# A change to a kernel

A Trainium2 kernel in raw Bass. Each change is traced through the code before it is run; then its result is given, and at the end why.

## The inputs

From the reference program:

~~~python
kernel_name = 'mk_macaron_d1_jaxref_r8_79d78f'
~~~

The reference program's inputs, by name, type and shape:

~~~text
L0_attn_x: float32 [8, 512, 128]
L0_attn_w1_w: float32 [128, 128]
L0_attn_w1_b: float32 [128]
L0_attn_v1_w: float32 [128, 128]
L0_attn_v1_b: float32 [128]
L0_attn_w2_w: float32 [128, 128]
L0_attn_w2_b: float32 [128]
L0_attn_conv_w: float32 [128, 1, 3]
L0_attn_A: float32 [64, 64]
L0_attn_Bm: float32 [64, 128]
L0_attn_Cm: float32 [128, 64]
L0_attn_ln1_g: float32 [128]
L0_attn_ln1_b: float32 [128]
L0_attn_ln2_g: float32 [128]
L0_attn_ln2_b: float32 [128]
L0_attn_ff1_w: float32 [256, 128]
L0_attn_ff1_b: float32 [256]
L0_attn_ff2_w: float32 [128, 256]
L0_attn_ff2_b: float32 [128]
L0_ffn_gate_w: float32 [128, 8]
L0_ffn_gate_b: float32 [8]
L0_ffn_w1: float32 [8, 128, 512]
L0_ffn_b1: float32 [8, 512]
L0_ffn_w2: float32 [8, 512, 128]
L0_ffn_b2: float32 [8, 128]
L0_ffn_ws1: float32 [128, 512]
L0_ffn_bs1: float32 [512]
L0_ffn_ws2: float32 [512, 128]
L0_ffn_bs2: float32 [128]
~~~

## The kernel

This version passes the check below. Parts that the changes do not touch are left out, as marked.

~~~python
from contextlib import ExitStack
import numpy as np
import concourse.bass as bass
from concourse import mybir
F32 = mybir.dt.float32
F32R = mybir.dt.float32r
I32 = mybir.dt.int32
ALU = mybir.AluOpType
ACT = mybir.ActivationFunctionType
AX = mybir.AxisListType
P = 128
TW = 512
SUB = TW // P
BW = 256
SB = BW // P
# ... lines 16 to 19 left out
def macaron_kernel(nc, x, w1_w, w1_b, v1_w, v1_b, w2_w, w2_b, conv_w, A, Bm, Cm, ln1_g, ln1_b, ln2_g, ln2_b,
                   ff1_w, ff1_b, ff2_w, ff2_b, gate_w, gate_b, ew1, eb1, ew2, eb2, sw1, sb1, sw2, sb2, out):
    NB, TS, D = x.shape
    E, _, HID = ew1.shape
    HC = HID // P
    WC = HC * P
    NT = NB * TS // TW
    NS = NT * SUB
    HS = NS // 2
    NST = A.shape[0]
    HB = NT // 2
    HALF_BLOCKS = (2 * HS * P - E) // BW + E
    NBLK = 2 * HALF_BLOCKS
# ... lines 33 to 47 left out
    xs_dram = nc.dram_tensor("sorted_x_dram", (NBLK * BW, D), F32).ap()
    ys_dram = nc.dram_tensor("sorted_y_dram", (NBLK * BW, D), F32).ap()
    with ExitStack() as ctx:
        def sb(name, shape, dt=F32, scope=ctx):
            return scope.enter_context(nc.sbuf_tensor(name, shape, dt))
        def sem(name):
            return ctx.enter_context(nc.semaphore(name))
        x_tok = sb("x_tok", [P, NS, D])
        W = sb("W", [P, E + 1, 4, WC], F32R)
        GB = sb("GB", [P, 2, HS, D])
# ... lines 58 to 64 stand in the diff
        ve = sb("ve", [P, NS])
        rstd = sb("rstd", [P, NS])
        ident = sb("ident", [P, P])
        before = sb("before", [P, P])
        ones = sb("ones", [P, P])
        rows = sb("rows", [P, P])
        colv = sb("colv", [P, n_rows])
        cw = sb("cw", [P, 3])
        zrow = sb("zrow", [P, D])
        gb = sb("gb", [P, E])
# ... lines 75 to 89 stand in the diff
        pw = sb("pw", [P, 2, P])
        with ExitStack() as phase:
            w1r = sb("w1r", [P, 2, 2, WC], F32R, phase)
            w2r = sb("w2r", [P, 2, 2, WC], F32R, phase)
# ... lines 94 to 105 stand in the diff
            nrm = sb("nrm", [P, 2, SUB, P], F32, phase)
# ... lines 107 to 116 stand in the diff
        TX, TY = T
        def col(name, k=0):
            return colv[:, cols[name] + k:cols[name] + k + 1]
        s_x = [sem(f"x{h}_loaded") for h in range(2)]
        s_wst = [sem(f"expert_weights{u}_loaded") for u in range(2)]
        s_whi = sem("expert_weights_hi")
        s_wlo = sem("expert_weights_lo")
        s_zrow = sem("rows_zeroed")
        s_bord = sem("borders_zeroed")
        s_ld = sem("constants_loaded")
        s_zero = sem("constants_zeroed")
        s_abd = sem("A_blocks_loaded")
        s_id = sem("ident_ready")
        s_wT = sem("weights_transposed")
        s_wc = sem("weights_ready")
        s_pp = sem("power_squared")
        s_pw = sem("power_ready")
        s_out = sem("out_stored")
        s_own = sem("held")
        s_chain = sem("vector_chain")
        chain = [0]
        def link(ins):
            chain[0] += 1
            ins.then_inc(s_chain, 1)
            nc.vector.wait_ge(s_chain, chain[0])
        def count(ins):
            chain[0] += 1
            ins.then_inc(s_chain, 1)
        def need(eng, s, v):
            if not isinstance(v, int) or v > 0:
                eng.wait_ge(s, v)
        def hold(eng, s, v):
            if not isinstance(v, int) or v > 0:
                eng.wait_ge(s, v)
                eng.sem_inc(s_own, 1)
        def pairs(eng, body):
            body(0)
            with eng.Fori(1, NT // 2) as j:
                body(j)
        def pipeline(eng, n, step):
            for b in (-1, 0, 1):
                step(b, b % 2)
            inner = (n - 3) // 2
            with eng.Fori(1, 1 + inner) as j:
                for u in range(2):
                    step(j * 2 + u, u)
            for b in range(2 + 2 * inner, n + 2):
# ... lines 164 to 175 stand in the diff
        G = {n: sem(f"attn_{n}") for n in GN}
        KN = ["nrm", "nrmT", "hT", "f1", "ge", "f2", "oe", "oT", "xr", "xd"]
        K = {n: sem(f"ff_{n}") for n in KN}
        def slot(t):
            return bass.ds(t * SUB, SUB)
        def tile(t):
            return bass.ds(t * TW, TW)
        def ln(src, lo=0, hi=None):
# ... lines 184 to 192 stand in the diff
            count(TT(lnt[:, 1, r], stats[:, r, 1], stats[:, r, 4], ALU.subtract))
            link(TT(lnt[:, 2, r], stats[:, r, 2], stats[:, r, 5], ALU.add))
            count(TS(mean[:, r], lnt[:, 0, r], 0.5, None, ALU.mult))
            count(TT(lnt[:, 3, r], lnt[:, 1, r], lnt[:, 1, r], ALU.mult))
            link(TS(lnt[:, 4, r], lnt[:, 2, r], 1.0 / D, EPS, ALU.mult, ALU.add))
            link(STT(ve[:, r], lnt[:, 3, r], 0.25, lnt[:, 4, r], ALU.mult, ALU.add))
            y0, sq, vy = lnt[:, 0, r], lnt[:, 1, r], lnt[:, 2, r]
            link(TS(y0.bitcast(I32), ve[:, r].bitcast(I32), -0.5, RSQRT_SEED, ALU.mult, ALU.add))
            steps = 4
            for i in range(steps):
                link(TT(sq, y0, y0, ALU.mult))
                link(STT(vy, sq, -0.5, ve[:, r], ALU.mult, ALU.mult))
                link(STT(rstd[:, r] if i == steps - 1 else y0, vy, 1.5, y0, ALU.add, ALU.mult))
        def normalise(dst, src, t, done):
            for s in range(SUB):
                i = t * SUB + s
                ins = nc.vector.tensor_scalar(dst[:, s, :], src[:, i, :], mean[:, bass.ds(i, 1)],
                                              rstd[:, bass.ds(i, 1)], ALU.subtract, ALU.mult)
            ins.then_inc(done, 1)
        def transpose_tile(bank, src, done):
            for s in range(SUB):
                ins = nc.tensor.transpose(bank[:, s * P:(s + 1) * P], src(s), ident[:])
            ins.then_inc(done, 1)
        NE = E + 1
        def scattered(sp, f, h):
            sp.wait_ge(FS[f][f"sc{h}"], 16 * 2 * HS)
# ... lines 219 to 227 stand in the diff
                    lo += 1
                with sp.Fori(lo // 2, hi // 2) as j:
                    for u in range(2):
# ... lines 231 to 265 stand in the diff
            pool.wait_ge(S["sc1"], 16 * 2 * HS)
            gather(0)
            gather(1)
        def routed_act(f, S, shared, n):
            act = nc.scalar
            def step(b, u):
                v = 1 - u
                if exists(b + 1, n):
                    need(act, S["up"], b * HC if isinstance(b, int) else b * HC)
                    if shared:
                        hold(act, s_whi, 1)
                        nc.scalar.activation(xbhi[:, v], xfT[:, bass.ds((b + 1) * BW, BW)],
                                             ACT.Copy).then_inc(S["xhi"], 1)
                    else:
                        act.wait_ge(S["TX"], b + 2)
                        nc.scalar.activation(xbhi[:, v], TX[:, 0:BW], ACT.Copy).then_inc(S["xhi"], 1)
                if exists(b, n):
                    need(act, S["split"], b - 1)
                    e = None if shared else act.value_load(eid[0:1, bass.ds(b, 1)], min_val=1, max_val=E)
                    for c in range(HC):
                        hold(act, S["up"], b * HC + c + 1)
                        bias = col("b1", c) if shared else colv[:, bass.ds(e * HC + (cols["b1"] + c), 1)]
                        nc.scalar.activation(hf[:, u, c], H[c][:, 0:BW], ACT.Gelu, bias=bias).then_inc(S["gelu"], 1)
                if exists(b - 2, n) and not shared:
                    act.wait_ge(S["TY"], b - 1)
                    if not (isinstance(b, int) and b - 4 < 0):
                        act.wait_ge(S[f"st{u}"], st_count(b, u))
                    nc.scalar.activation(yo[:, u], TY[:, 0:BW], ACT.Copy).then_inc(S["yo"], 1)
                if exists(b - 1, n):
                    need(act, S["TY"], b - 2)
                    hold(act, S["y"], b)
                    if shared:
                        bias = col("b2")
                    else:
# ... lines 300 to 305 stand in the diff
                                  yo[:, u].rearrange("p (s d) -> p s d", d=D)).then_inc(S[f"st{u}"], 16)
            pipeline(act, n, step)
        def st_count(b, u):
            return 16 * ((b - 4) // 2 + 1) if isinstance(b, int) else (b - (2 + u)) * 8
        def routed_dve(f, S, shared, n):
            dve = nc.vector
            TT = nc.vector.tensor_tensor
            def step(b, u):
                v = 1 - u
                if exists(b + 1, n):
                    if not shared:
                        e = dve.value_load(eid[0:1, bass.ds(b + 1, 1)], min_val=1, max_val=E)
                        need(dve, S["up"], b * HC)
                        nc.vector.tensor_copy(w1r[:, v].rearrange("p a w -> p (a w)"),
                                              W[:, e, 0:2].rearrange("p a w -> p (a w)").bitcast(F32)
                                              ).then_inc(S["w1"], 1)
                    else:
                        need(dve, S["up"], b * HC)
                    dve.wait_ge(S["xhi"], b + 2)
# ... lines 325 to 337 stand in the diff
                    dve.wait_ge(S["TY"], b - 1)
                    xs = x_tok[:, bass.ds((b - 2) * SB, SB), :]
                    nc.vector.scalar_tensor_tensor(xs, TY[:, 0:BW].rearrange("p (s d) -> p s d", d=D), 0.5, xs,
                                                   ALU.mult, ALU.add).then_inc(S["yo"], 1)
                if exists(b, n):
                    dve.wait_ge(S["hhi"], b + 1)
                    TT(hlo[:, u], hf[:, u], hhi[:, u].bitcast(F32), ALU.subtract).then_inc(S["split"], 1)
            pipeline(dve, n, step)
        def routed_pe(f, S, shared, n):
            pe = nc.tensor
            MM = nc.tensor.matmul
            def step(b, u):
                v = 1 - u
                if exists(b + 1, n) and not shared:
                    pe.wait_ge(S[f"in{v}"], 16 * ((b + 1) // 2 + 1) if isinstance(b, int) else (b + (3 - v)) * 8)
                    need(pe, S["xlo"], b + 1)
                    for s in range(SB):
                        ins = nc.tensor.transpose(TX[:, s * P:(s + 1) * P], xin[:, v, s, :], ident[:])
                    ins.then_inc(S["TX"], 1)
                if exists(b, n):
                    whi, wlo = (W[:, 0, 0], W[:, 0, 1]) if shared else (w1r[:, u, 0], w1r[:, u, 1])
                    pe.wait_ge(S["xlo"], b + 1)
                    if not shared:
                        pe.wait_ge(S["w1"], b + 1)
                    for c in range(HC):
# ... lines 363 to 366 left out
                        MM(H[c][:, 0:BW], wlo[:, ws], xbhi[:, u], start=False, stop=True).then_inc(S["up"], 1)
                if exists(b - 2, n):
                    pe.wait_ge(S["yT"], b - 1)
                    need(pe, S["yo"], b - 2)
                    for s in range(SB):
                        ins = nc.tensor.transpose(TY[:, s * P:(s + 1) * P], yT[:, u, s * P:(s + 1) * P], ident[:])
                    ins.then_inc(S["TY"], 1)
                if exists(b - 1, n):
                    whi, wlo = (W[:, 0, 2], W[:, 0, 3]) if shared else (w2r[:, v, 0], w2r[:, v, 1])
# ... lines 376 to 381 stand in the diff
                        MM(Y[v][:, 0:BW], whi[:, ws], hhi[:, v, c], start=c == 0, stop=False)
                        MM(Y[v][:, 0:BW], whi[:, ws], hlo[:, v, c], start=False, stop=False)
# ... lines 384 to 438 stand in the diff
                link(TT(tb[:], ta[:], tok3(rank[:]), ALU.mult))
                link(TR(key[:], tb[:], AX.X, ALU.max))
                link(TT(sel[:], tok3(rank[:]), ex3(key[:]), ALU.is_equal))
            pick(m1, k1, sel1)
            link(TS(ta[:], sel1[:], -1.0, 1.0, ALU.mult, ALU.add))
            link(TT(tb[:], lt[:], ta[:], ALU.mult))
            link(STT(lt[:], sel1[:], NEG, tb[:], ALU.mult, ALU.add))
# ... lines 446 to 483 stand in the diff
                for k in range(2):
# ... lines 485 to 521 stand in the diff
            for l in range(L):
                s = 1 << l
                out_.append((l, s - 1, 2 * s - 1, 2 * s, TW // (2 * s)))
            k = 1
            while k < TW // CH:
                out_.append((L + k.bit_length() - 1, CH - 1, CH - 1 + CH * k, CH, TW // CH - k))
                k *= 2
            for l in reversed(range(L)):
                s = 1 << l
                out_.append((l, 2 * s - 1, 3 * s - 1, 2 * s, TW // (2 * s) - 1))
            return out_
        def pieces(cnt):
            nb = max(1, min(HB, TW // cnt))
            return [(b, min(nb, HB - b)) for b in range(0, HB, nb)]
        def strided(b, nb, first, stride, cnt):
            return V[:, b:b + nb, first:first + stride * (cnt - 1) + 1:stride]
# ... lines 538 to 550 stand in the diff
                    normalise(nrm[:, h], res_tok, at(j, h), G["nrm"])
                for h in range(2):
                    k = j * 2 + h
                    dve.wait_ge(G["x1e"], k + 1)
                    need(dve, G["xc"], k - 1)
                    nc.vector.tensor_scalar(cvb[:, h], x1p[:, h, 0:TW], cw[:, 0:1], None, ALU.mult).then_inc(G["c1"], 1)
                for i in (1, 2):
                    for h in range(2):
                        k = j * 2 + h
                        dve.wait_ge(G["c1" if i == 1 else "c2"], k + 1)
                        STT(cvb[:, h], x1p[:, h, i:i + TW], cw[:, i:i + 1], cvb[:, h], ALU.mult,
                            ALU.add).then_inc(G["c2" if i == 1 else "cv"], 1)
                for h in range(2):
# ... lines 564 to 570 stand in the diff
                for b, nb in pieces(cnt):
                    dve.wait_ge(G["sp"], done + 1)
                    v = strided(b, nb, dst, st, cnt)
                    TT(v, v, BANKS[done % 4][:, 0:nb * cnt].rearrange("p (b c) -> p b c", c=cnt),
                       ALU.add).then_inc(G["sd"], 1)
                    done += 1
            def gate(j):
                for h in range(2):
# ... lines 579 to 581 left out
                    TT(cvb[:, h], H[h][:], v_all[:, tile(at(j, h))], ALU.mult).then_inc(G["gm"], 1)
                for h in range(2):
                    dve.wait_ge(G["oT"], j * 2 + h + 1)
                    xs = res_tok[:, slot(at(j, h)), :]
                    TT(xs, xs, T[h][:].rearrange("p (s d) -> p s d", d=D), ALU.add).then_inc(G["rd"], 1)
            pairs(dve, gate)
            dve.wait_ge(G["rd"], NT)
            ln(lambda i: res_tok[:, i, :])
            def feed(j):
# ... lines 591 to 593 left out
                for v in range(2):
                    xs = x_tok[:, slot(j * 2 + v), :]
                    TT(xs, xs, res_tok[:, slot(j * 2 + v), :], ALU.add).then_inc(K["xr"], 1)
                for v in range(2):
                    t = j * 2 + v
                    dve.wait_ge(K["oT"], t + 1)
                    dve.wait_ge(K["xr"], t + 1)
                    xs = x_tok[:, slot(t), :]
                    TT(xs, xs, T[v][:].rearrange("p (s d) -> p s d", d=D), ALU.add).then_inc(K["xd"], 1)
            pairs(dve, feed)
        def attn_pool():
            nc.gpsimd.wait_ge(BS[0][1]["yo"], NBLK)
            nc.gpsimd.memset(x1p[:], 0.0).then_inc(s_bord, 1)
        def attn_act():
            act = nc.scalar
            def mix(j):
                for h in range(2):
                    k = j * 2 + h
                    act.wait_ge(G["nrmT"], k + 1)
                    need(act, G["pv"], k - 1)
                    nc.scalar.activation(hT[:, h], T[h][:], ACT.Identity, scale=col("ln1_g"),
                                         bias=col("ln1_b")).then_inc(G["hT"], 1)
                for h in range(2):
                    k = j * 2 + h
                    act.wait_ge(G["p1"], k + 1)
                    need(act, G["cv"], k - 1)
                    if isinstance(k, int) and k == 0:
                        act.wait_ge(s_bord, 1)
                    nc.scalar.activation(x1p[:, h, 1:TW + 1], H[2 * h][:], ACT.Identity,
                                         bias=col("w1_b")).then_inc(G["x1e"], 1)
                    hold(act, G["pv"], k + 1)
                    nc.scalar.activation(v_all[:, tile(at(j, h))], H[2 * h + 1][:], ACT.Silu,
                                         bias=col("v1_b")).then_inc(G["vs"], 1)
                for h in range(2):
                    k = j * 2 + h
                    act.wait_ge(G["cv"], k + 1)
                    need(act, G["pu"], k - 1)
                    nc.scalar.activation(xcb[:, h], cvb[:, h], ACT.Silu).then_inc(G["xc"], 1)
            pairs(act, mix)
            act.wait_ge(G["sd"], N_SW)
            def gate(j):
                hold(act, G["py"], j * 2)
                nc.scalar.activation(hst[:], Vt[:, bass.ds(j * TW, TW)], ACT.Copy).then_inc(G["hs"], 1)
                for h in range(2):
# ... lines 638 to 640 left out
                    nc.scalar.activation(ob[:, h], H[2 + h][:], ACT.Identity, bias=col("w2_b")).then_inc(G["oe"], 1)
# ... lines 642 to 662 left out
        def attn_pe():
            pe = nc.tensor
            MM = nc.tensor.matmul
            def mix(j):
                for h in range(2):
                    k = j * 2 + h
                    pe.wait_ge(G["nrm"], k + 1)
                    need(pe, G["hT"], k - 1)
                    transpose_tile(T[h], lambda s: nrm[:, h, s, :], G["nrmT"])
                for h in range(2):
                    k = j * 2 + h
                    pe.wait_ge(G["hT"], k + 1)
                    need(pe, G["x1e"], k - 1)
                    MM(H[2 * h][:], wT[:, W1], hT[:, h], start=True, stop=True).then_inc(G["p1"], 1)
                    need(pe, G["vs"], k - 1)
                    MM(H[2 * h + 1][:], wT[:, V1], hT[:, h], start=True, stop=True).then_inc(G["pv"], 1)
                for h in range(2):
                    k = j * 2 + h
                    pe.wait_ge(G["xc"], k + 1)
                    need(pe, G["ue"], k - 1)
                    MM(Y[h][h * NST:(h + 1) * NST, :], wT[:, BM, 0:NST], xcb[:, h], start=True,
                       stop=True).then_inc(G["pu"], 1)
# ... lines 685 to 715 left out
            def feed(j):
# ... lines 717 to 720 left out
                    transpose_tile(T[v], lambda s: nrm[:, v, s, :], K["nrmT"])
# ... lines 722 to 727 left out
                for v in range(2):
                    t = j * 2 + v
                    need(pe, K["oe"], t - 1)
                    for c in range(2):
                        pe.wait_ge(K["ge"], t * 2 + c + 1)
                        ins = MM(Y[v][:], wT[:, F2 + c], gel[:, v, c], start=c == 0, stop=c == 1)
# ... lines 734 to 756 left out
        def _(sp):
            for dst, src in loads[:N_BIG]:
                sp.dma_start(dst, src).then_inc(s_ld, 16)
            for h in range(2):
                sl = slice(h * HS, (h + 1) * HS)
                sp.dma_start(x_tok[:, sl, :], x_view[:, sl, :]).then_inc(s_x[h], 16)
            for dst, src in loads[N_BIG:]:
                sp.dma_start(dst, src).then_inc(s_ld, 16)
            sp.wait_ge(s_zero, 2)
            for h in range(2):
                sp.dma_start(pw[h * NST:(h + 1) * NST, 0, h * NST:(h + 1) * NST], A).then_inc(s_abd, 16)
            for n in range(NE):
                if n >= 2:
                    sp.wait_ge(s_wlo, n - 1)
                for k in range(2):
                    dst = wstage[:, n % 2, k * WC:(k + 1) * WC]
                    dst = dst if k == 0 else dst.rearrange("p (c d) -> p c d", d=D)
                    sp.dma_start(dst, w_view(n, k)).then_inc(s_wst[n % 2], 16)
                if n in (1, 3):
                    h = n // 2
                    nr = HALF_BLOCKS * SB
                    sp.dma_start(xs_dram[h * nr * P:(h + 1) * nr * P, :].rearrange("(p n) d -> p n d", p=P),
                                 zrow[:, :].unsqueeze(1).to_broadcast([P, nr, P])).then_inc(s_zrow, 16)
            ffn_sp(0)
            ffn_sp(1)
            for h in range(2):
                for q in range(4):
                    sl = slice(h * HS + q * HS // 4, h * HS + (q + 1) * HS // 4)
                    sp.wait_ge(FS[1]["comb"], sl.stop)
                    sp.dma_start(out_view[:, sl, :], x_tok[:, sl, :]).then_inc(s_out, 16)
            sp.wait_ge(s_out, 16 * 8)
        @block.gpsimd
        def _(pool):
# ... lines 790 to 792 left out
            pool.memset(ones[:], 1.0).then_inc(s_zero, 1)
            pool.memset(before[:], 1.0).then_inc(s_zero, 1)
            for e in range(E):
                pool.memset(rank[:, e:e + 1], float(E - e)).then_inc(s_zero, 1)
            pool.iota(starts[:], [[BW, HALF_BLOCKS]], base=0, channel_multiplier=0,
                      allow_small_or_imprecise_dtypes=True).then_inc(s_zero, 1)
            pool.wait_ge(s_zero, 6 + E)
# ... lines 800 to 803 left out
            for n in range(NE):
                pool.wait_ge(s_whi, n + 1)
                w4 = W[:, n].rearrange("p (k q) w -> p k q w", q=2)
                nc.gpsimd.tensor_tensor(w4[:, :, 1], wstage[:, n % 2].rearrange("p (k w) -> p k w", k=2),
                                        w4[:, :, 0].bitcast(F32), ALU.subtract).then_inc(s_wlo, 1)
# ... lines 809 to 812 left out
        def _(act):
            for b in range(2):
                act.wait_ge(s_wT, b + 1)
                n = (4 if b == 0 else 3) * P + (0 if b == 0 else NST)
                nc.scalar.activation(wT[:, 4 * b:4 * b + 4].rearrange("p b d -> p (b d)")[:, 0:n], H[b][:, 0:n],
                                     ACT.Copy).then_inc(s_wc, 1)
            act.wait_ge(s_wT, 3)
            nc.scalar.activation(wT[:, CM], H[2][:, 0:P], ACT.Copy).then_inc(s_wc, 1)
            nc.scalar.activation(colv[:], H[2][:, P:P + n_rows], ACT.Copy).then_inc(s_wc, 1)
            nc.scalar.activation(pwT[:, 0], H[2][:, 2 * P:3 * P], ACT.Copy).then_inc(s_wc, 1)
            for l in range(1, SQ):
                act.wait_ge(s_pp, l)
                nc.scalar.activation(pw[:, l % 2], H[3][:, 0:P], ACT.Copy).then_inc(s_pw, 1)
                nc.scalar.activation(pwT[:, l], H[3][:, P:2 * P], ACT.Copy).then_inc(s_pw, 1)
            for n in range(NE):
                act.wait_ge(s_wst[n % 2], 32 * (n // 2 + 1))
                w4 = W[:, n].rearrange("p (k q) w -> p k q w", q=2)
# ... lines 830 to 847 stand in the diff
            pe.wait_ge(s_ld, 16 * N_LD)
            pe.wait_ge(s_abd, 32)
            TR = nc.tensor.transpose
            for b in range(7):
                ins = TR(H[b // 4][:, b % 4 * P:b % 4 * P + P], stage[:, b], ident[:])
                if b == 3:
                    ins.then_inc(s_wT, 1)
            TR(H[1][:, 3 * P:3 * P + NST], stage[0:NST, BM], ident[0:NST, 0:NST]).then_inc(s_wT, 1)
            TR(H[2][:, 0:P], stage[:, CM], ident[:])
            TR(H[2][:, P:P + n_rows], rows[0:n_rows, :], ident[0:n_rows, 0:n_rows])
            TR(H[2][:, 2 * P:3 * P], pw[:, 0], ident[:]).then_inc(s_wT, 1)
# ... lines 859 to 893 left out
~~~

## The check

Each version is built for the chip and then run in the instruction-level simulator with its race detector on. The run must end, and the outputs must be finite and agree with the reference within bounds. A version can fail by a data race, a semaphore race, a deadlock, NaN or inf, wrong values, a read of memory that it has not written, or a refusal by the build. The simulator fills memory that was never written with NaN and refuses most reads of bytes that still belong to an earlier tile.

## Change 1, to the kernel above

~~~diff
--- before.py
+++ after.py
@@ -58,7 +58,7 @@
         res_tok = GB[:, :, :, :].rearrange("p a s d -> p (a s) d")
         wstage = GB[:, 1].rearrange("p (u w) d -> p u (w d)", u=2)
         XA = sb("XA", [P, HS, D])
-        XN = [XA[:, :, :], GB[:, 0]]
+        XN = lambda i: XA[:, i, :] if i < HS else GB[:, 0, i - HS, :]
         stats = sb("stats", [P, NS, 6])
         mean = sb("mean", [P, NS])
         lnt = sb("lnt", [P, 5, NS])
@@ -75,15 +75,15 @@
         gw = sb("gw", [P, E])
         rank = sb("rank", [P, E])
         starts = sb("starts", [P, HALF_BLOCKS])
-        lt, ta, tb, sel1, sel2 = (sb(f"route_{k}", [P, HS, E]) for k in ("logit", "a", "b", "sel1", "sel2"))
-        m1, m2, k1, k2, dd, ex, sm = (sb(f"route_{k}", [P, HS]) for k in ("m1", "m2", "k1", "k2", "d", "ex", "sum"))
-        wab = sb("wab", [P, 2, 2, HS])
-        posf = sb("posf", [P, 2, HS])
-        posI = sb("posI", [P, 2, 2, HS], I32)
-        cntI = sb("cntI", [P, 2, E], I32)
-        ends = sb("ends", [P, 3, E])
-        cmp_ = sb("cmp", [1, HALF_BLOCKS, E])
-        eidf = sb("eidf", [1, HALF_BLOCKS])
+        lt, ta, tb, sel1, sel2 = (sb(f"route_{k}", [P, NS, E]) for k in ("logit", "a", "b", "sel1", "sel2"))
+        m1, m2, k1, k2, dd, ex, sm = (sb(f"route_{k}", [P, NS]) for k in ("m1", "m2", "k1", "k2", "d", "ex", "sum"))
+        wab = sb("wab", [P, 2, NS])
+        posf = sb("posf", [P, 2, NS])
+        posI = sb("posI", [P, 2, NS], I32)
+        cntI = sb("cntI", [P, 2, 2, E], I32)
+        ends = sb("ends", [P, 3, 2, E])
+        cmp_ = sb("cmp", [1, 2, HALF_BLOCKS, E])
+        eidf = sb("eidf", [1, NBLK])
         eid = sb("eid", [1, NBLK], I32)
         wT = sb("wT", [P, 9, P])
         pwT = sb("pwT", [P, 9, P])
@@ -94,12 +94,13 @@
             hf = sb("hf", [P, 2, HC, BW], F32, phase)
             hhi = sb("hhi", [P, 2, HC, BW], F32R, phase)
             hlo = sb("hlo", [P, 2, HC, BW], F32R, phase)
-            xfT = sb("xfT", [P, NS * P], F32, phase)
             xin = sb("xin", [P, 2, SB, D], F32, phase)
             xbhi = sb("xbhi", [P, 2, BW], F32R, phase)
             xblo = sb("xblo", [P, 2, BW], F32R, phase)
             yT = sb("yT", [P, 2, BW], F32, phase)
             yo = sb("yo", [P, 2, BW], F32, phase)
+            xfT = sb("xfT", [P, NS * P], F32, phase)
+            GBB = xfT[:, :].rearrange("p (k s d) -> p k s d", k=2, d=D)
         with ExitStack() as phase:
             v_all = sb("v_all", [P, NT * TW], F32, phase)
             Vt = sb("Vt", [P, HB * TW], F32, phase)
@@ -107,10 +108,12 @@
             hT = sb("hT", [P, 2, TW], F32, phase)
             cvb = sb("cvb", [P, 2, TW], F32, phase)
             xcb = sb("xcb", [P, 2, TW], F32, phase)
+            x1p = sb("x1p", [P, 2, TW + 2], F32, phase)
+            used = NT * TW + HB * TW + 2 * SUB * P + 6 * TW + 2 * (TW + 2)
+            sb("below_xfT", [P, 2 * 4 * WC + 3 * 2 * HC * BW + 5 * 2 * BW - used], F32, phase)
             gel = sb("gel", [P, 2, 2, TW], F32, phase)
             hst = sb("hst", [P, TW], F32, phase)
             ob = sb("ob", [P, 2, TW], F32, phase)
-            x1p = sb("x1p", [P, 2, TW + 2], F32, phase)
         H = [ctx.enter_context(nc.psum_tensor(f"H{c}", [P, TW], F32)) for c in range(HC)]
         Y = [ctx.enter_context(nc.psum_tensor(f"Y{c}", [P, TW], F32)) for c in range(2)]
         T = [ctx.enter_context(nc.psum_tensor(f"T{c}", [P, TW], F32)) for c in range(2)]
@@ -164,12 +167,12 @@
                 step(b, b % 2)
         def exists(b, n):
             return not isinstance(b, int) or 0 <= b < n
-        FN = ["nrm0", "nrm1", "nrmT", "xfT", "gates", "m", "pre", "d", "ex", "pos0", "pos1", "sc0", "sc1",
+        FN = ["nrm", "nrmT", "xfT", "gates", "m", "pre", "d", "ex", "pos", "sc0", "sc1",
               "ga0", "ga1", "ga2", "ga3", "gb0", "gb1", "gb2", "gb3", "x2", "comb"]
         FS = [{n: sem(f"ffn{f}_{n}") for n in FN} for f in range(2)]
         BN = ["TX", "xhi", "xlo", "w1", "w2", "up", "gelu", "hhi", "split", "y", "yT", "TY", "yo", "in0", "in1",
-              "st0", "st1"]
-        BS = [[{n: sem(f"ffn{f}_{k}_{n}") for n in BN if k == "routed" or n not in ("w1", "w2", "in0", "in1", "st0", "st1")}
+              "st0", "st1", "wl0", "wl1"]
+        BS = [[{n: sem(f"ffn{f}_{k}_{n}") for n in BN if k == "routed" or n not in ("w1", "w2", "in0", "in1", "st0", "st1", "wl0", "wl1")}
                for k in ("shared", "routed")] for f in range(2)]
         GN = ["res", "nrm", "nrmT", "hT", "p1", "pv", "x1e", "vs", "c1", "c2", "cv", "xc", "pu", "ue", "sp", "sd", "hs", "py",
               "gm", "pw", "oe", "oT", "rd"]
@@ -184,9 +187,8 @@
             hi = NS if hi is None else hi
             TT, TS, STT = nc.vector.tensor_tensor, nc.vector.tensor_scalar, nc.vector.scalar_tensor_tensor
             r = slice(lo, hi)
-            with nc.vector.Fori(lo // SUB, hi // SUB) as t:
-                for s in range(SUB):
-                    nc.vector.bn_stats(stats[:, t * SUB + s, :], src(t * SUB + s)).then_inc(s_chain, 1)
+            for i in range(lo, hi):
+                nc.vector.bn_stats(stats[:, i, :], src(i)).then_inc(s_chain, 1)
             chain[0] += hi - lo
             nc.vector.wait_ge(s_chain, chain[0])
             count(TT(lnt[:, 0, r], stats[:, r, 1], stats[:, r, 4], ALU.add))
@@ -219,9 +221,17 @@
         def ffn_sp(f):
             sp, S = nc.sync, BS[f][1]
             def load(b, u):
+                rows_in(b, u)
+                if not isinstance(b, int) or b > 0:
+                    w2_lo(b - 1, 1 - u)
+            def rows_in(b, u):
                 need(sp, S["TX"], b - 1)
                 sp.dma_start(xin[:, u], xs_dram[bass.ds(b * BW, BW), :].rearrange("(s p) d -> p s d", p=P)
                              ).then_inc(S[f"in{u}"], 16)
+            def w2_lo(b, u):
+                e = sp.value_load(eid[0:1, bass.ds(b, 1)], min_val=1, max_val=E)
+                need(sp, S["y"], b - 1)
+                sp.dma_start(w2r[:, u, 1].bitcast(F32), W[:, e, 3].bitcast(F32)).then_inc(S[f"wl{u}"], 16)
             def span(lo, hi):
                 while lo < hi and (lo < 2 or lo % 2):
                     load(lo, lo % 2)
@@ -231,35 +241,35 @@
                         load(j * 2 + u, u)
                 if hi % 2:
                     load(hi - 1, 0)
+            sp.wait_ge(FS[f]["pos"], 2)
             scattered(sp, f, 0)
             span(0, HALF_BLOCKS)
             scattered(sp, f, 1)
             span(HALF_BLOCKS, NBLK)
+            w2_lo(NBLK - 1, (NBLK - 1) % 2)
         def ffn_pool(f):
             pool, S, B = nc.gpsimd, FS[f], BS[f][1]
             def rows_of(h, k, s):
-                return bass.IndirectOffsetOnAxis(posI[:, h, k, s:s + 1], 0)
+                return bass.IndirectOffsetOnAxis(posI[:, k, h * HS + s:h * HS + s + 1], 0)
             def scatter(h):
                 pool.wait_ge(s_zrow, 16 * 2)
                 if f:
                     pool.wait_ge(BS[0][1]["in0"], 16 * (NBLK // 2))
                     pool.wait_ge(BS[0][1]["in1"], 16 * (NBLK // 2))
-                pool.wait_ge(S[f"nrm{h}"], HS)
-                pool.wait_ge(S[f"pos{h}"], 2)
+                pool.wait_ge(S["nrm"], NS)
+                pool.wait_ge(S["pos"], 1)
                 for s in range(HS):
                     for k in range(2):
-                        pool.indirect_dma_start(xs_dram[:, :], rows_of(h, k, s), XN[h][:, s, :],
+                        pool.indirect_dma_start(xs_dram[:, :], rows_of(h, k, s), XN(h * HS + s),
                                                 None).then_inc(S[f"sc{h}"], 16)
             def gather(h):
                 ends_ = (h + 1) * HALF_BLOCKS
                 pool.wait_ge(B["st0"], 16 * ((ends_ + 1) // 2))
                 pool.wait_ge(B["st1"], 16 * (ends_ // 2))
                 for q in range(4):
-                    if h:
-                        pool.wait_ge(S["comb"], (q + 1) * HS // 4)
                     for s in range(q * HS // 4, (q + 1) * HS // 4):
                         for k in range(2):
-                            pool.indirect_dma_start(GB[:, k, s, :], None, ys_dram[0:ends_ * BW, :],
+                            pool.indirect_dma_start((GB, GBB)[h][:, k, s, :], None, ys_dram[0:ends_ * BW, :],
                                                     rows_of(h, k, s)).then_inc(S[f"g{'ab'[h]}{q}"], 16)
             scatter(0)
             scatter(1)
@@ -300,6 +310,9 @@
                         e2 = act.value_load(eid[0:1, bass.ds(b - 1, 1)], min_val=1, max_val=E)
                         bias = colv[:, bass.ds(e2 + cols["b2"], 1)]
                     nc.scalar.activation(yT[:, v], Y[v][:, 0:BW], ACT.Identity, bias=bias).then_inc(S["yT"], 1)
+                if exists(b, n) and not shared:
+                    hold(act, S["y"], b - 1)
+                    nc.scalar.activation(w2r[:, u, 0], W[:, e, 2].bitcast(F32), ACT.Copy).then_inc(S["w2"], 1)
                 if exists(b - 2, n) and not shared:
                     act.wait_ge(S["yo"], b - 1)
                     act.dma_start(ys_dram[bass.ds((b - 2) * BW, BW), :].rearrange("(s p) d -> p s d", p=P),
@@ -325,13 +338,7 @@
                     x32 = xfT[:, bass.ds((b + 1) * BW, BW)] if shared else TX[:, 0:BW]
                     TT(xblo[:, v], x32, xbhi[:, v].bitcast(F32), ALU.subtract).then_inc(S["xlo"], 1)
                 if exists(b, n):
-                    if not shared:
-                        e = dve.value_load(eid[0:1, bass.ds(b, 1)], min_val=1, max_val=E)
                     need(dve, S["y"], b - 1)
-                    if not shared:
-                        nc.vector.tensor_copy(w2r[:, u].rearrange("p a w -> p (a w)"),
-                                              W[:, e, 2:4].rearrange("p a w -> p (a w)").bitcast(F32)
-                                              ).then_inc(S["w2"], 1)
                     dve.wait_ge(S["gelu"], b * HC + HC)
                     nc.vector.tensor_copy(hhi[:, u], hf[:, u]).then_inc(S["hhi"], 1)
                 if exists(b - 2, n) and shared:
@@ -376,6 +383,7 @@
                     pe.wait_ge(S["split"], b)
                     if not shared:
                         pe.wait_ge(S["w2"], b)
+                        pe.wait_ge(S[f"wl{v}"], 16 * ((b - 1) // 2 + 1) if isinstance(b, int) else (b + (1 - v)) * 8)
                     need(pe, S["yT"], b - 2)
                     for c in range(HC):
                         ws = slice(c * P, (c + 1) * P)
@@ -384,55 +392,55 @@
                         ins = MM(Y[v][:, 0:BW], wlo[:, ws], hhi[:, v, c], start=False, stop=c == HC - 1)
                     ins.then_inc(S["y"], 1)
             pipeline(pe, n, step)
-        def prepare_dve(f, h):
+        def prepare_dve(f):
             dve, S = nc.vector, FS[f]
             if f == 0:
-                dve.wait_ge(s_x[h], 16)
-            ln(lambda i: x_tok[:, i, :], h * HS, (h + 1) * HS)
-            if f == 0 and h == 0:
+                dve.wait_ge(s_x[0], 16)
+                dve.wait_ge(s_x[1], 16)
+            ln(lambda i: x_tok[:, i, :])
+            if f == 0:
                 dve.wait_ge(s_wT, 3)
-            with dve.Fori(0, HS // SUB) as t:
+            for i in range(NS):
+                nc.vector.tensor_scalar(XN(i), x_tok[:, i, :], mean[:, i:i + 1], rstd[:, i:i + 1], ALU.subtract,
+                                        ALU.mult).then_inc(S["nrm"], 1)
+        def prepare_pe(f):
+            pe, S = nc.tensor, FS[f]
+            for t in range(NT):
+                pe.wait_ge(S["nrm"], (t + 1) * SUB)
+                need(pe, S["xfT"], t - HC + 1)
+                transpose_tile(H[t % HC], lambda s: XN(t * SUB + s), S["nrmT"])
+            for t in range(NT):
+                pe.wait_ge(S["xfT"], t + 1)
                 for s in range(SUB):
                     i = t * SUB + s
-                    nc.vector.tensor_scalar(XN[h][:, i, :], x_tok[:, i + h * HS, :], mean[:, bass.ds(i + h * HS, 1)],
-                                            rstd[:, bass.ds(i + h * HS, 1)], ALU.subtract,
-                                            ALU.mult).then_inc(S[f"nrm{h}"], 1)
-        def prepare_pe(f, h):
-            pe, S = nc.tensor, FS[f]
-            pe.wait_ge(S[f"nrm{h}"], HS)
-            for t in range(HS // SUB):
-                n = h * (HS // SUB) + t
-                need(pe, S["xfT"], n - HC + 1)
-                transpose_tile(H[t], lambda s: XN[h][:, t * SUB + s, :], S["nrmT"])
-            for t in range(HS // SUB):
-                n = h * (HS // SUB) + t
-                pe.wait_ge(S["xfT"], n + 1)
-                for s in range(SUB):
-                    i = t * SUB + s
-                    ins = nc.tensor.matmul(Y[h][:, i * E:(i + 1) * E], xfT[:, (h * HS + i) * P:(h * HS + i + 1) * P],
-                                           gw[:], start=True, stop=True)
+                    c = (i % HS) * E
+                    ins = nc.tensor.matmul(Y[i // HS][:, c:c + E], xfT[:, i * P:(i + 1) * P], gw[:], start=True,
+                                           stop=True)
             ins.then_inc(S["gates"], 1)
-            pe.wait_ge(S["m"], h + 1)
+            pe.wait_ge(S["m"], 1)
             ms = ta[:, :, :].rearrange("p s e -> p (s e)")
-            nc.tensor.matmul(TX[:, 0:P], before[:], ms, start=True, stop=True)
-            nc.tensor.matmul(TX[:, P:2 * P], ones[:], ms, start=True, stop=True).then_inc(S["pre"], 1)
-        def prepare_act(f, h):
+            nc.tensor.matmul(TX[:, 0:2 * P], before[:], ms, start=True, stop=True)
+            nc.tensor.matmul(TX[:, 2 * P:4 * P], ones[:], ms, start=True, stop=True).then_inc(S["pre"], 1)
+        def prepare_act(f):
             act, S = nc.scalar, FS[f]
-            for t in range(HS // SUB):
-                n = h * (HS // SUB) + t
-                act.wait_ge(S["nrmT"], n + 1)
-                nc.scalar.activation(xfT[:, n * TW:(n + 1) * TW], H[t][:], ACT.Copy).then_inc(S["xfT"], 1)
-            act.wait_ge(S["d"], h + 1)
-            nc.scalar.activation(ex[:], dd[:], ACT.Exp).then_inc(S["ex"], 1)
-        def route_dve(f, h):
+            for t in range(NT):
+                act.wait_ge(S["nrmT"], t + 1)
+                nc.scalar.activation(xfT[:, t * TW:(t + 1) * TW], H[t % HC][:], ACT.Copy).then_inc(S["xfT"], 1)
+        def softmax_act(f):
+            nc.scalar.wait_ge(FS[f]["d"], 1)
+            nc.scalar.activation(ex[:], dd[:], ACT.Exp).then_inc(FS[f]["ex"], 1)
+        def route_dve(f):
             dve, S = nc.vector, FS[f]
-            ex3 = lambda a: a.unsqueeze(2).to_broadcast([P, HS, E])
-            tok3 = lambda a: a.unsqueeze(1).to_broadcast([P, HS, E])
+            ex3 = lambda a: a.unsqueeze(2).to_broadcast([P, NS, E])
+            tok3 = lambda a: a.unsqueeze(1).to_broadcast([P, NS, E])
             TT, TR, TS = nc.vector.tensor_tensor, nc.vector.tensor_reduce, nc.vector.tensor_scalar
             STT = nc.vector.scalar_tensor_tensor
-            dve.wait_ge(S["gates"], h + 1)
+            dve.wait_ge(S["gates"], 1)
             dve.wait_ge(s_ld, 16 * N_LD)
-            link(TT(lt[:], Y[h][:, 0:P].rearrange("p (s e) -> p s e", e=E), tok3(gb[:]), ALU.add))
+            for h in range(2):
+                ins = TT(lt[:, h * HS:(h + 1) * HS], Y[h][:, 0:P].rearrange("p (s e) -> p s e", e=E),
+                         tok3(gb[:])[:, 0:HS], ALU.add)
+                (link if h else count)(ins)
             def pick(m, key, sel):
                 link(TR(m[:], lt[:], AX.X, ALU.max))
                 link(TT(ta[:], lt[:], ex3(m[:]), ALU.is_equal))
@@ -446,38 +454,46 @@
             pick(m2, k2, sel2)
             TT(dd[:], m2[:], m1[:], ALU.subtract).then_inc(S["d"], 1)
             TT(ta[:], sel1[:], sel2[:], ALU.add).then_inc(S["m"], 1)
-            dve.wait_ge(S["ex"], h + 1)
+            dve.wait_ge(S["ex"], 1)
             link(TS(sm[:], ex[:], 1.0, None, ALU.add))
             link(nc.vector.reciprocal(m1[:], sm[:]))
             link(TT(m2[:], ex[:], m1[:], ALU.mult))
-            TS(wab[:, h, 0], m1[:], 0.5, None, ALU.mult).then_inc(S["x2"], 1)
-            TS(wab[:, h, 1], m2[:], 0.5, None, ALU.mult).then_inc(S["x2"], 1)
-            dve.wait_ge(S["pre"], h + 1)
-            pre = TX[:, 0:P].rearrange("p (s e) -> p s e", e=E)
-            tot = TX[:, P:2 * P].rearrange("p (s e) -> p s e", e=E)
-            for e in range(E):
-                ins = nc.vector.tensor_tensor_scan(tb[:, :, e], ones[:, 0:HS], tot[:, :, e], 0.0, ALU.mult, ALU.add)
+            TS(wab[:, 0], m1[:], 0.5, None, ALU.mult).then_inc(S["x2"], 1)
+            TS(wab[:, 1], m2[:], 0.5, None, ALU.mult).then_inc(S["x2"], 1)
+            dve.wait_ge(S["pre"], 1)
+            pre = TX[:, 0:2 * P].rearrange("p (s e) -> p s e", e=E)
+            tot = TX[:, 2 * P:4 * P].rearrange("p (s e) -> p s e", e=E)
+            by_half = lambda a: a.rearrange("p (h s) e -> p h s e", h=2)
+            for h in range(2):
+                r = slice(h * HS, (h + 1) * HS)
+                for e in range(E):
+                    ins = nc.vector.tensor_tensor_scan(tb[:, r, e], ones[:, 0:HS], tot[:, r, e], 0.0, ALU.mult,
+                                                       ALU.add)
             link(ins)
-            link(TS(cntI[:, 0], tb[:, HS - 1, :], float(BW - 1), None, ALU.add))
+            link(TS(cntI[:, 0], by_half(tb[:, :, :])[:, :, HS - 1, :], float(BW - 1), None, ALU.add))
             link(TS(cntI[:, 1], cntI[:, 0], BW.bit_length() - 1, BW.bit_length() - 1, ALU.logical_shift_right,
                     ALU.logical_shift_left))
             link(nc.vector.tensor_copy(ends[:, 0], cntI[:, 1]))
-            link(nc.vector.tensor_tensor_scan(ends[:, 1], ones[:, 0:E], ends[:, 0], 0.0, ALU.mult, ALU.add))
-            link(TT(ends[:, 2], ends[:, 1], ends[:, 0], ALU.subtract))
+            for h in range(2):
+                ins = nc.vector.tensor_tensor_scan(ends[:, 1, h], ones[:, 0:E], ends[:, 0, h], 0.0, ALU.mult, ALU.add)
+                (link if h else count)(ins)
+            count(TT(ends[:, 2, 0], ends[:, 1, 0], ends[:, 0, 0], ALU.subtract))
+            count(STT(ends[:, 2, 1], ends[:, 1, 1], float(HALF_BLOCKS * BW), ends[:, 0, 1], ALU.add, ALU.subtract))
             link(TT(ta[:], tb[:], tot, ALU.subtract))
             link(TT(tb[:], ta[:], pre, ALU.add))
-            link(TT(ta[:], tb[:], tok3(ends[:, 2]), ALU.add))
-            for k, sel in enumerate((sel1, sel2)):
-                link(TT(tb[:], ta[:], sel[:], ALU.mult))
-                link(TR(posf[:, k], tb[:], AX.X, ALU.add))
-            TS(posI[:, h], posf[:], float(h * HALF_BLOCKS * BW), None, ALU.add).then_inc(S[f"pos{h}"], 1)
-            NBH = [1, HALF_BLOCKS, E]
-            link(TT(cmp_[:], starts[0:1, :].unsqueeze(2).to_broadcast(NBH), ends[0:1, 1].unsqueeze(1).to_broadcast(NBH),
-                    ALU.is_ge))
-            link(TR(eidf[:], cmp_[:], AX.X, ALU.add))
-            TS(eid[0:1, h * HALF_BLOCKS:(h + 1) * HALF_BLOCKS], eidf[:], float(E - 1), 1.0, ALU.min,
-               ALU.add).then_inc(S[f"pos{h}"], 1)
-        def combine(f, h, after=None):
+            link(TT(by_half(ta[:, :, :]), by_half(tb[:, :, :]), ends[:, 2].unsqueeze(2).to_broadcast([P, 2, HS, E]),
+                    ALU.add))
+            count(TT(tb[:], ta[:], sel1[:], ALU.mult))
+            link(TT(lt[:], ta[:], sel2[:], ALU.mult))
+            count(TR(posf[:, 0], tb[:], AX.X, ALU.add))
+            link(TR(posf[:, 1], lt[:], AX.X, ALU.add))
+            nc.vector.tensor_copy(posI[:], posf[:]).then_inc(S["pos"], 1)
+            NBH = [1, 2, HALF_BLOCKS, E]
+            link(TT(cmp_[:], starts[0:1, :].unsqueeze(1).unsqueeze(3).to_broadcast(NBH),
+                    ends[0:1, 1].unsqueeze(2).to_broadcast(NBH), ALU.is_ge))
+            link(TR(eidf[:].rearrange("a (h b) -> a h b", h=2), cmp_[:], AX.X, ALU.add))
+            TS(eid[:], eidf[:], float(E - 1), 1.0, ALU.min, ALU.add).then_inc(S["pos"], 1)
+        def combine(f, h):
             dve, S = nc.vector, FS[f]
             for q in range(4):
                 dve.wait_ge(S[f"g{'ab'[h]}{q}"], 16 * 2 * HS // 4)
@@ -485,37 +501,30 @@
                     for s in range(q * HS // 4, (q + 1) * HS // 4):
                         xs = x_tok[:, h * HS + s, :]
                         if k:
-                            dve.wait_ge(S["x2"], 4 + h * HS + s + 1)
-                        nc.vector.scalar_tensor_tensor(xs, GB[:, k, s, :], wab[:, h, k, s:s + 1], xs, ALU.mult,
+                            dve.wait_ge(S["x2"], 2 + h * HS + s + 1)
+                        nc.vector.scalar_tensor_tensor(xs, (GB, GBB)[h][:, k, s, :], wab[:, k, h * HS + s:h * HS + s + 1], xs, ALU.mult,
                                                        ALU.add).then_inc(S["comb" if k else "x2"], 1)
         def ffn_dve(f):
-            prepare_dve(f, 0)
-            route_dve(f, 0)
-            if f == 0:
-                nc.vector.wait_ge(s_wlo, 1)
-            prepare_dve(f, 1)
-            route_dve(f, 1)
+            prepare_dve(f)
+            route_dve(f)
             routed_dve(f, BS[f][0], True, SHBLK)
             nc.vector.wait_ge(s_wlo, NE)
             routed_dve(f, BS[f][1], False, NBLK)
             nc.vector.wait_ge(BS[f][0]["yo"], SHBLK)
-            combine(f, 0)
-            combine(f, 1)
         def ffn_act(f):
             routed_act(f, BS[f][0], True, SHBLK)
-            for h in range(2):
-                nc.scalar.wait_ge(FS[f][f"pos{h}"], 2)
+            nc.scalar.wait_ge(s_wlo, NE)
+            nc.scalar.wait_ge(FS[f]["pos"], 2)
             routed_act(f, BS[f][1], False, NBLK)
         def ffn_pe(f):
-            prepare_pe(f, 0)
-            prepare_pe(f, 1)
+            prepare_pe(f)
             nc.tensor.wait_ge(s_wlo, 1)
             routed_pe(f, BS[f][0], True, SHBLK)
             routed_pe(f, BS[f][1], False, NBLK)
         V = Vt[:, :].rearrange("p (b t) -> p b t", t=TW)
         BANKS = H
         def at(j, h):
-            return j + HB * h
+            return j * 2 + h
         def sweeps():
             L = CH.bit_length() - 1
             out_ = []
@@ -538,13 +547,17 @@
         def attn_dve():
             dve = nc.vector
             TT, STT = nc.vector.tensor_tensor, nc.vector.scalar_tensor_tensor
-            dve.wait_ge(FS[0]["comb"], NS)
-            ln(lambda i: x_tok[:, i, :])
-            with dve.Fori(0, NT) as t:
-                normalise(res_tok[:, slot(t), :], x_tok, t, G["res"])
-            dve.wait_ge(G["res"], NT)
-            ln(lambda i: res_tok[:, i, :])
             dve.wait_ge(s_ld, 16 * N_LD)
+            def norms(h):
+                sl = range(h * HS, (h + 1) * HS)
+                combine(0, h)
+                dve.wait_ge(FS[0]["comb"], sl.stop)
+                ln(lambda i: x_tok[:, i, :], sl.start, sl.stop)
+                for i in sl:
+                    nc.vector.tensor_scalar(res_tok[:, i, :], x_tok[:, i, :], mean[:, i:i + 1], rstd[:, i:i + 1],
+                                            ALU.subtract, ALU.mult).then_inc(G["res"], 1)
+                dve.wait_ge(G["res"], sl.stop)
+                ln(lambda i: res_tok[:, i, :], sl.start, sl.stop)
             def mix(j):
                 for h in range(2):
                     need(dve, G["nrmT"], j * 2 + h - 1)
@@ -564,7 +577,14 @@
                     dve.wait_ge(G["pu"], j * 2 + h + 1)
                     hs = slice(h * NST, (h + 1) * NST)
                     nc.vector.tensor_copy(Vt[hs, bass.ds(j * TW, TW)], Y[h][hs, :]).then_inc(G["ue"], 1)
-            pairs(dve, mix)
+            norms(0)
+            for u in range(2):
+                dve.wait_ge(BS[0][1][f"st{u}"], 16 * NBLK // 2)
+            mix(0)
+            mix(1)
+            norms(1)
+            with dve.Fori(2, NT // 2) as j:
+                mix(j)
             done = 0
             dve.wait_ge(G["ue"], NT)
             for n, (_, _, dst, st, cnt) in enumerate(sweeps()):
@@ -830,18 +850,20 @@
                 nc.scalar.activation(w4[:, :, 0], wstage[:, n % 2].rearrange("p (k w) -> p k w", k=2),
                                      ACT.Copy).then_inc(s_whi, 1)
                 if n == 1:
-                    prepare_act(0, 0)
-            prepare_act(0, 1)
+                    prepare_act(0)
+            softmax_act(0)
             ffn_act(0)
             attn_act()
-            prepare_act(1, 0)
-            prepare_act(1, 1)
+            prepare_act(1)
+            softmax_act(1)
             ffn_act(1)
         @block.vector
         def _(dve):
             ffn_dve(0)
             attn_dve()
             ffn_dve(1)
+            combine(1, 0)
+            combine(1, 1)
         @block.tensor
         def _(pe):
             pe.wait_ge(s_id, 2)
~~~

### Trace

1. Hunks in order.
- `XN` becomes a per-slot function: XA below HS, `GB[:, 0]` above.
- Route buffers are widened from HS to NS; `posI`, `wab`, `ends`, `cntI`, `cmp_`, `eidf` get new shapes.
- `xfT` moves to the end of phase one, with view `GBB`. `x1p` moves up, and a `below_xfT` pad puts gel, hst and ob over xfT.
- Semaphores: `nrm0/1` and `pos0/1` merge; `wl0/1` are added.
- `ln` runs an unrolled Python loop of `bn_stats`.
- SP copies the low half of w2 by DMA (`w2_lo`); ACT copies the high half; DVE loses both.
- Scatter and gather use the new indices; `gather(1)` goes to GBB and its `comb` wait goes.
- prepare, route and softmax cover all NS slots at once; DVE's `s_wlo, 1` wait goes.
- `combine(0, h)` moves into `norms(h)` of attention; `combine(1, h)` follows `ffn_dve(1)`; `at` becomes `j * 2 + h`.

2. Sizes. D is 128. `Y[h][:, 0:P]` viewed as (s, e) gives HS*E = 128. The printed names H[0..3], with eight banks, fit HC = 4 and WC = 512. For illustration take NT = 8: NS = 32, HS = 16, E = 8, HALF_BLOCKS = 15+8 = 23, NBLK = 46.

3. Does xfT survive until `combine(0, 1)`? Floats below xfT are 4096+6144+2560 = 12800. `used` is 4096+2048+1024+3072+1028 = 11268, so the pad is 1532 and gel starts at 12800 or a few aligned floats above. Only gel, hst and ob touch xfT. ACT writes hst after `act.wait_ge(G["sd"], N_SW)`, which follows every mix and so `norms(1)`. GBB needs 2*16*128 = 4096 floats, exactly xfT. This closes.

4. Does attention overwrite live routed buffers? nrm and hT lie over hhi; cvb and xcb over hlo; x1p over xin and xbhi and the start of xblo. DVE waits for `st{u}` at 16*46/2 = 368, the full 23 stores of each slot, before `mix(0)`. Those stores follow yo, TY and y of all blocks. Pool's memset waits `yo >= NBLK`. Ordered.

5. Does `gather(0)` hit XN's second half in `GB[:, 0]`? Pool waits `sc1` at 16*2*HS first. `gather(1)` no longer touches GB, so `res_tok[:, 0:16]` may be written once `comb >= 16`. The gathers need nothing from DVE's attention, so the memset that raises `s_bord` cannot wait in a circle.

6. `w2_lo` counts. Block 0 uses slot 0 and is issued in `load(1)`; PE asks 16*((1-1)//2+1) = 16. Middle trip b = 10, u = 0, v = 1: block 9 needs 16*5 = 80, and (10+0)*8 = 80. Last: `w2_lo(45, 1)`, 23rd in slot 1, 368. Reuse waits `y >= b - 1`, so block b-2 has been consumed. In `load(b)` the waits are TX >= b-1 and y >= b-2, both met by PE step b-2. No cycle.

7. Does SP read W low before Pool writes it? SP's last weight wait is `s_wlo >= 7` (n = 8). Block 0 starts at 0, so with a non-empty first expert it uses e = 1, which that wait covers. From b = 2 on the y wait carries DVE's `s_wlo, NE`. Block 1 comes after TX >= 1 and uses a low expert unless the routing is extreme. A weak spot, not a demonstrated failure.

8. ACT's `w2r[:, u, 0]` copy holds `y >= b - 1`; ACT waits `s_wlo, NE`. PE asks `w2 >= b` for block b-1. The counts agree. The DMA writes `w2r[:, u, 1].bitcast(F32)`, so no dtype cast arises on SP, where the Trainium skill's page on DMA allows none. It does not say whether the builder objects to a float32r matmul operand produced this way.

9. Route. ms is 32*8 = 256 wide, TX holds 256+256 = 512 floats, one bank, both matmuls start=True with no accumulation. `ends[:, 2, 1]` adds 23*256 = 5888, matching the old offset. `lt` is reused after pick. The `pos` increments are posI then eid; Pool wants 1, SP and ACT want 2. H reuse at t = 4 needs xfT >= 1, the reader of t = 0.

10. The tile order `at = j*2+h`: `norms(0)` covers slots 0..15, tiles 0..3, which mix(0) and mix(1) use. gate uses the same `at`. x1p's zero borders and the per-tile sweeps treat tiles alike, so pairing does not matter in the printed lines.

11. Moved reads in `ln`. For f = 1 the DVE order is `attn_dve()` then `ffn_dve(1)`. The last work of attention is `pairs(dve, feed)`, whose last statement is `TT(xs, xs, T[v][:]..., ALU.add).then_inc(K["xd"], 1)`. In the last trip j = 3 it writes x_tok slots 24..27 (t = 6) and 28..31 (t = 7). Which wait covers these before `prepare_dve(1)` reads them?

12. Before its `ln`, `prepare_dve` waits only on `s_x`, and only for f == 0. Then `ln(lambda i: x_tok[:, i, :])` issues `bn_stats` for i = 0..31 in a row; the first `s_chain` wait comes after all 32. No printed DVE line waits on `K["xd"]`. The last waits in feed are `oT >= 8` and `xr >= 8`; the xr increments precede both final xd writes, so they prove nothing about them. PE's oT precedes them too.

13. Why did the old form hold? It ran `ln` on slots 0..15 first. Those were written in trips 0 and 1, and the xr waits of trips 2 and 3 cover them, because xr of trip 2 follows xd of trip 1 on DVE. Slots 16..31 were read only after the chain waits of the first half's ln and routing. Taking both halves at once removes that cover for slots 24..31.

14. Does DVE's own queue order it? The Trainium skill's VectorE page says the drain does not make a same-engine read-after-write safe, and that a semaphore is needed; it also measured that one intervening op hides the staleness. With 24 `bn_stats` between, values may come out right on silicon, but no semaphore orders write and read. Everywhere else this kernel waits for such pairs: `dve.wait_ge(G["rd"], NT)` before an ln, and `x2` before the k = 1 add.

15. Weighing: the unordered x_tok pair in slots 24..31 is present on every schedule and comes at the start of the second FFN. The float32r question of step 8 and the early W read of step 7 remain possible only. Forecast: the race detector should report the `bn_stats` read of x_tok against the final `xd` write.

Verdict before the run: it fails with a data race (chance of passing: 14 in 100).

### Result

The version failed with a data race.

~~~text
RaceCondition: Single-core race (core 0)
READ(x_tok) without proper synchronization with prior op WRITE(x_tok) which is DVE instruction #822, but this READ is only synchronized with DVE instructions through #821.
Prior Instruction I-4525 : DVE TensorTensor wait:S[ff_xr]>=R[DVE_tmp_4456] out=[dt.float32@x_tok_set:R[DVE_tmp_4518][[4096, 128], [1, 512]]] in=[dt.float32@x_tok_set:R[DVE_tmp_4518][[4096, 128], [1, 512]], dt.float32@T0_set:[[512, 128], [1, 512]]] op=AluOpType.add  update:S[ff_xd]++1
Current Instruction I-4557 : DVE BNStats out=[dt.float32@stats_set+144:[[192, 128], [1, 6]]] in=[dt.float32@x_tok_set+3072:[[4096, 128], [1, 128]]]  update:S[vector_chain]++1
~~~

## Trying a fix

Step 12 found this: `BNStats` I-4557 reads x_tok at 3072, slot 24 (its `stats` offset 144 is 24*6), while write #822, I-4525, which raises `ff_xd`, lacks a wait. `prepare_dve(1)` must wait for all NT increments of `K["xd"]` before `ln`.

~~~diff
--- before.py
+++ after.py
@@ -398,4 +398,6 @@
                 dve.wait_ge(s_x[0], 16)
                 dve.wait_ge(s_x[1], 16)
+            else:
+                dve.wait_ge(K["xd"], NT)
             ln(lambda i: x_tok[:, i, :])
             if f == 0:
~~~

Each tile's final add in `feed` raises `xd` once, so count NT puts every x_tok write before the first `bn_stats` of the second FFN. The awaited adds precede the wait in the same queue and need nothing after it, so no deadlock arises. The remaining risk is a fault in the second FFN that this race hid; its routing and `w2_lo` hand-offs repeat those of the first, which the run had already passed. Chance of passing: 88 in 100.

The patched version passed the check.

The run confirms that waiting for all NT increments of `xd` removes the race and that nothing later in the second FFN fails in the simulator; the patched version was not run on a chip. This is a cure by real ordering. It holds back the reads of slots 0..23 too, which the `xr` waits of the last trip already covered. The rest of the change stays. A wait after `pairs(dve, feed)` would have served as well.

## Why change 1 failed

The deciding rule, in the message and the kernel's own waits, is that queue order on VectorE does not order a write before a read. A later wait on the writer, or on a compute instruction behind it in the same queue, does. Before the change, the `xr` waits of the last trip covered slots 0 to 15, and the chain waits of the first half's `ln` and routing covered the rest.

On a chip harm is unlikely (not run): the Trainium skill's VectorE page measured that one intervening op removes such staleness, and here 24 `bn_stats` and another add intervene; it still calls the drain no read-after-write fence.

The trace in hindsight. Steps 11 to 13 decided it, and they hold: the missing `xd` wait, slots 24..31, and the cover that the half-by-half order gave.

The lines left out at the start of `feed` come before both adds of their trip, so a wait there could not cover the last two `xd` writes.

Step 8's float32r doubt is settled as regards the build, since the simulator ran. Step 7 did not weigh that SP first waits for the `sc0` scatters; whether Pool issues those behind its last write of W is in lines left out. The read that it doubts stands unchanged in the patched version. The check accepted it for its inputs, whose routing is not printed.

To carry over. When a phase split in halves is merged into one pass over a buffer, list the waits between the halves and check that the last same-engine writes of the previous phase still have a semaphore wait or an explicit drain before the first read of their slots.
